# A change to a kernel

A Trainium2 kernel in raw Bass. Each change is traced through the code before it is run; then its result is given, and at the end why.

## The inputs

From the reference program:

~~~python
kernel_name = 'mk_macaron_d1_jaxref_r8_6ac093'
~~~

The reference program's inputs, by name, type and shape:

~~~text
L0_attn_x: float32 [1, 2048, 256]
L0_attn_ln1_w: float32 [256]
L0_attn_ln1_b: float32 [256]
L0_attn_ln2_w: float32 [256]
L0_attn_ln2_b: float32 [256]
L0_attn_time_decay: float32 [256]
L0_attn_time_first: float32 [256]
L0_attn_tmk: float32 [256]
L0_attn_tmv: float32 [256]
L0_attn_tmr: float32 [256]
L0_attn_Wk: float32 [256, 256]
L0_attn_Wv: float32 [256, 256]
L0_attn_Wr: float32 [256, 256]
L0_attn_Wo: float32 [256, 256]
L0_attn_cmk: float32 [256]
L0_attn_cmr: float32 [256]
L0_attn_Wck: float32 [1024, 256]
L0_attn_Wcv: float32 [256, 1024]
L0_attn_Wcr: float32 [256, 256]
L0_ffn_lut: float32 [16]
L0_ffn_gate_idx: int32 [688, 256]
L0_ffn_up_idx: int32 [688, 256]
L0_ffn_down_idx: int32 [256, 688]
~~~

## The kernel

This version passes the check below. Parts that the changes do not touch are left out, as marked.

~~~python
from contextlib import ExitStack
import concourse.bass as bass
from concourse import mybir
P = 128
F32 = mybir.dt.float32
F32R = mybir.dt.float32r
I32 = mybir.dt.int32
ALU = mybir.AluOpType
ACT = mybir.ActivationFunctionType
T, C, I, H = 2048, 256, 688, 1024
EPS = 1e-5
NEG_INF = -1e38
CT = 256
NC = T // CT
TT = CT // P
KC = C // P
W = TT * C
IP = 3
KI = 2 * IP
IPAD = KI * P
ILAST = I - (KI - 1) * P
KH = H // P
HP = KH // 2
HID = KH + 2
LUT = 16
PARAMS = ["ln1_w", "ln1_b", "ln2_w", "ln2_b", "time_decay", "time_first", "tmk", "tmv", "tmr", "cmk", "cmr"]
SQUARE = ["Wk", "Wv", "Wr", "Wo", "Wcr"]
LOOP0, LOOP1 = 4, NC
def need(eng, sem, value):
    if isinstance(value, int) and value <= 0:
        return
    eng.wait_ge(sem, value)
def upto(per, index, count):
    if isinstance(count, int) and count <= 0:
        return 0
    return per * (count - 1) + index + 1
def build(nc, x, params, lut, idx_gate, idx_up, idx_down, square, wck, wcv, out):
    with ExitStack() as ctx:
        def sb(name, shape, dt=F32):
            return ctx.enter_context(nc.sbuf_tensor(name, [P, *shape], dt))
        def sem(name):
            return ctx.enter_context(nc.semaphore(name))
        gu = [[ctx.enter_context(nc.psum_tensor(f"gu{i}{j}", [P, 2, CT], F32)) for j in range(2)] for i in range(2)]
        bankA = ctx.enter_context(nc.psum_tensor("bankA", [P, 2, CT], F32))
        bankB = ctx.enter_context(nc.psum_tensor("bankB", [P, 2, CT], F32))
        bankC = ctx.enter_context(nc.psum_tensor("bankC", [P, 2, CT], F32))
        bankT = ctx.enter_context(nc.psum_tensor("bankT", [P, 2, CT], F32))
# ... lines 48 to 50 left out
        w_sq = [sb(f"w_sq{s}", [len(SQUARE), KC, C], F32R) for s in ("_hi", "_lo")]
# ... lines 52 to 60 left out
        mhalf, eps, minus = sb("mhalf", [TT]), sb("eps", [TT]), sb("minus", [TT])
        x_in = sb("x_in", [TT, C])
        z03_tok = sb("z03_tok", [TT, C])
        z12_tok = sb("z12_tok", [TT, C])
        z0 = [sb(f"z0{s}", [KC, CT], F32R) for s in ("_hi", "_lo")]
# ... lines 66 to 69 left out
        EARLY = len(SQUARE) * W + KC * H + KH * C + W
        with nc.sbuf_tensor("early", [P, EARLY], F32) as early:
            pass
        mix = [sb(f"mix{s}", [3, KC, CT], F32R) for s in ("_hi", "_lo")]
        cmix = [sb(f"cmix{s}", [2, KC, CT], F32R) for s in ("_hi", "_lo")]
        att = [sb(f"att{s}", [KC, CT], F32R) for s in ("_hi", "_lo")]
        z3 = [sb(f"z3{s}", [KC, CT], F32R) for s in ("_hi", "_lo")]
        st6 = sb("st6", [4, TT, 6])
        mv = sb("mv", [4, TT, 2])
        veps = sb("veps", [4, TT])
        rstd = sb("rstd", [4, TT])
        nbias = sb("nbias", [4, TT])
        nmean = sb("nmean", [4, TT])
        veps2, scale2, shift2 = (sb(n, [2, TT]) for n in ("veps2", "scale2", "shift2"))
        DECODE = 2 * KC * I + KI * C + 2 * 8 * W
        region = sb("region", [DECODE])
        at = [0]
        def take(*shape):
            n = 1
            for s in shape:
                n *= s
            v = region[:, at[0]:at[0] + n]
            at[0] += n
            if len(shape) == 2:
                v = v.rearrange("p (a b) -> p a b", a=shape[0])
            if len(shape) == 3:
                v = v.rearrange("p (a b c) -> p a b c", a=shape[0], b=shape[1])
            return v
# ... lines 98 to 111 left out
        er = take(KC, CT)
        kv_m = take(KC, CT)
        n1 = take(KC, CT)
        n2 = take(KC, CT)
# ... lines 116 to 119 left out
        th = take(TT, C)
# ... lines 121 to 129 left out
        s_x, s_out = sem("s_x"), sem("s_out")
        g_ident, g_clear, g_leaf, g_wlo = (sem(f"g_{n}") for n in ("ident", "clear", "leaf", "wlo"))
        v_init, v_clear, v_lutd, v_bit, v_mask, v_sel, v_raw = (sem(f"v_{n}") for n in ("init", "clear", "lutd", "bit", "mask", "sel", "raw"))
# ... lines 133 to 138 left out
        a_zh = {k: sem(f"a_zh{k}") for k in (0, 3)}
        v_zl = {k: sem(f"v_zl{k}") for k in (0, 3)}
        p_t = [sem(f"p_t{k}") for k in range(4)]
        p_gu, a_sil, v_h, a_hh, g_hl = ([sem(f"{n}{s}") for s in "AC"] for n in ("p_gu", "a_sil", "v_h", "a_hh", "g_hl"))
        p_dn = [sem(f"p_dn{s}") for s in "AC"]
        v_x1, v_out = sem("v_x1"), sem("v_out")
        a_cy1, a_xn1, v_dx1 = sem("a_cy1"), sem("a_xn1"), sem("v_dx1")
        v_xm, a_xmh, v_xml = sem("v_xm"), sem("a_xmh"), sem("v_xml")
        p_k, p_v, p_r = sem("p_k"), sem("p_v"), sem("p_r")
        v_cyw, v_pp, v_ng, a_er, a_re, a_ex = (sem(n) for n in ("v_cyw", "v_pp", "v_ng", "a_er", "a_re", "a_ex"))
        v_m, v_ab, v_n1, v_n2, g_d1, v_n, g_dn, v_de, v_rc, v_at, v_atl = (
            sem(n) for n in ("v_m", "v_ab", "v_n1", "v_n2", "g_d1", "v_n", "g_dn", "v_de", "v_rc", "v_at", "v_atl"))
        a_ath = sem("a_ath")
        p_wo, v_x2 = sem("p_wo"), sem("v_x2")
        a_cy2, a_xn2, v_dx2 = sem("a_cy2"), sem("a_xn2"), sem("v_dx2")
        v_cm, a_cmh, v_cml = sem("v_cm"), sem("a_cmh"), sem("v_cml")
        p_cr, a_th = sem("p_cr"), sem("a_th")
        p_ck, a_rl, v_h2, a_h2h, g_h2l = (sem(n) for n in ("p_ck", "a_rl", "v_h2", "a_h2h", "g_h2l"))
        p_cv, v_t3, v_x3 = sem("p_cv"), sem("v_t3"), sem("v_x3")
        def pcol(name, k):
            return par[:, PARAMS.index(name), k:k + 1]
        def flat(t):
            return t[:].rearrange("p a b -> p (a b)") if len(t.shape) == 3 else t
        def ck_bank(p):
            return gu[BANKS[TILES.index(("M", p))]][p % 2]
        TILES = [("M", 0), ("M", 1), ("M", 2), ("M", 3), ("A", 0), ("A", 1), ("A", 2), ("C", 0), ("C", 1), ("C", 2)]
        BANKS = [0, 0, 1, 1, 0, 1, 0, 1, 0, 1]
        SLOTS = [i % 2 for i in range(len(TILES))]
        PLACES = [1, 2, 3, 4, 0, 1, 2, 3, 4, 0]
        LAG = {"A": 0, "M": 2, "C": 2}
        def hid_at(stage, k):
            return 2 * PLACES[TILES.index((stage, k // 2))] + k % 2
        def hid_pair(tile):
            q = 2 * PLACES[TILES.index(tile)]
            return slice(q, q + 2)
        def last_user(slot_of, tile, it):
            i = TILES.index(tile)
            for back, js in ((0, range(i - 1, -1, -1)), (1, range(len(TILES) - 1, -1, -1))):
                for j in js:
                    c = it - back - LAG[TILES[j][0]]
                    there = 0 <= c < NC if isinstance(c, int) else True
                    if slot_of[j] == slot_of[i] and there:
                        return TILES[j], c
            return None
        product_of = {"A": v_h[0], "C": v_h[1], "M": v_h2}
        lo_of = {"A": g_hl[0], "C": g_hl[1], "M": g_h2l}
        def wait_slot(eng, slot_of, tile, it, sem_of):
            before = last_user(slot_of, tile, it)
            if before is not None:
                (stage, p), c = before
                need(eng, sem_of[stage], upto(HP if stage == "M" else IP, p, c + 1))
# ... lines 190 to 197 left out
        NSL, NGU = len(slices), 2 * IP
        ACT_LEAVES = 4
# ... lines 200 to 202 left out
        NRAW = len(raws)
        def two(t, cols):
            return t[:, 0:2 * cols].rearrange("p (k c) -> p k c", k=2)
        block = ctx.enter_context(nc.Block())
        @block.sync
        def _(sp):
            sp.dma_start(lutb[:], lut).then_inc(l_lut, 16)
            def load_x(a):
                need(sp, v_x1, a)
                sp.dma_start(x_in[:], x[bass.ds(a * CT, CT), :].rearrange("(t p) c -> p t c", p=P)).then_inc(s_x, 16)
            for p in range(IP):
                c0, c1 = p * 2 * P, min((p + 1) * 2 * P, I)
# ... lines 215 to 228 left out
            def store(d):
                sp.wait_ge(v_out, d + 1)
                sp.dma_start(out[bass.ds(d * CT, CT), :].rearrange("(t p) c -> p t c", p=P), out_sb).then_inc(s_out, 16)
            for a in range(1, LOOP0):
# ... lines 233 to 241 left out
        def _(pe):
            def product(parts, lo_waits, terms):
                for half in range(2):
                    if half == 1:
                        for s, v in lo_waits:
                            pe.wait_ge(s, v)
                    for n, (o, weight, acts, stationary) in enumerate(terms):
                        for w, x in (((0, 0), (1, 0)) if half == 0 else ((0, 1),)):
                            l, m = (weight[w], acts[x]) if stationary == "weight" else (acts[x], weight[w])
                            first = half == 0 and n == 0 and w == 0 and parts[0]
                            last = half == 1 and n == len(terms) - 1 and parts[1]
                            mm = pe.matmul(o, l, m, start=first, stop=last, skip_group_check=True)
                return mm
            def feat(bank, weight, cols, acts):
                return [(bank[:, i, :], [u[:, k, c0:c0 + P] for u in weight], [h[:, k, :] for h in acts], "weight")
                        for i, c0 in enumerate(cols) for k in range(KC)]
            def tok(bank, weight, acts, tiles):
                return [(bank[:, t, :], [u[:, kw, :] for u in weight], [h[:, ka, t * P:(t + 1) * P] for h in acts], "acts")
                        for kw, ka in tiles for t in range(TT)]
            def transposes(k, c, src, free_sem, free_count):
                pe.wait_ge(a_z[k], c + 1)
                need(pe, free_sem, free_count)
                for t in range(TT):
                    for f in range(KC):
                        mm = pe.transpose(bankT[:, f, t * P:(t + 1) * P], src[:, t, f * P:(f + 1) * P], ident[:])
                mm.then_inc(p_t[k], 1)
            def kvr(b):
                for j, (bank, done, free_sem, count) in enumerate((
                        (bankA, p_k, a_th, b),
                        (bankB, p_v, v_x1, b + 1),
                        (bankC, p_r, v_out, b - 1))):
                    pe.wait_ge(a_xmh, upto(3, j, b + 1))
                    need(pe, free_sem, count)
                    product((True, True), [(v_xml, upto(3, j, b + 1))],
                            feat(bank, [w[:, j] for w in w_sq], (0, P), [h[:, j] for h in mix])).then_inc(done, 1)
            def cv(c, free_sem, count):
                pe.wait_ge(free_sem, count)
                for g in range(HP):
                    pe.wait_ge(a_h2h, upto(HP, g, c + 1))
                    mm = product((g == 0, g == HP - 1), [(g_h2l, upto(HP, g, c + 1))],
                                 tok(bankA, w_cv, hid, [(k, hid_at("M", k)) for k in (2 * g, 2 * g + 1)]))
                mm.then_inc(p_cv, 1)
            def gate_up(tile, c, it):
                s, p = "AC".index(tile[0]), tile[1]
                bank, z = gu[BANKS[TILES.index(tile)]], (z0, z3)[s]
                wait_slot(pe, BANKS, tile, it, product_of)
                for m, w in enumerate((w_gate, w_up)):
                    lo_waits = [(v_zl[(0, 3)[s]], c + 1)] if p == 0 and m == 0 else []
                    mm = product((True, True), lo_waits, feat(bank[m], w, (2 * p * P, (2 * p + 1) * P), z))
                mm.then_inc(p_gu[s], 1)
            def down(s, c, bank, pairs):
                for p in pairs:
                    pe.wait_ge(a_hh[s], upto(IP, p, c + 1))
                    mm = product((p == 0, p == IP - 1), [(g_hl[s], upto(IP, p, c + 1))],
                                 tok(bank, w_down, hid, [(k, hid_at("AC"[s], k)) for k in (2 * p, 2 * p + 1)]))
                if pairs[-1] == IP - 1:
                    mm.then_inc(p_dn[s], 1)
            def att_out(b, free_sem, count):
                pe.wait_ge(a_ath, b + 1)
                pe.wait_ge(free_sem, count)
                product((True, True), [(v_atl, b + 1)], tok(bankA, [w[:, 3] for w in w_sq], att, [(k, k) for k in range(KC)])
                        ).then_inc(p_wo, 1)
            def cr(c):
                pe.wait_ge(a_cmh, upto(2, 0, c + 1))
                pe.wait_ge(v_x2, c + 1)
                product((True, True), [(v_cml, upto(2, 0, c + 1))],
                        tok(bankA, [w[:, 4] for w in w_sq], [h[:, 0] for h in cmix], [(k, k) for k in range(KC)])
                        ).then_inc(p_cr, 1)
            def ck(c, g, it):
                if g == 0:
                    pe.wait_ge(a_cmh, upto(2, 1, c + 1))
                if g % 2 == 0:
                    wait_slot(pe, BANKS, ("M", g), it, product_of)
                product((True, True), [(v_cml, upto(2, 1, c + 1))] if g == 0 else [],
                        feat(ck_bank(g), w_ck, (2 * g * P, (2 * g + 1) * P), [h[:, 1] for h in cmix])).then_inc(p_ck, 1)
            def iteration(it, A, B, C_, D):
                a, b, c, d = it, it - 1, it - 2, it - 3
                if D:
                    pe.wait_ge(a_er, c + 1 if C_ else NC)
                    down(1, d, bankC, (0, 1))
                if B:
                    transposes(1, b, z12_tok, *((a_xn2, c + 1) if C_ else (a_xn2, 0)))
                if D:
                    down(1, d, bankC, (2,))
                if A:
                    transposes(0, a, z03_tok, a_xn1, b + 1)
                if C_:
                    cr(c)
                    for g in range(HP):
                        ck(c, g, it)
                if A:
                    if A and not B:
                        pe.wait_ge(a_whi, 2)
                        pe.wait_ge(g_wlo, 2)
                    pe.wait_ge(a_zh[0], a + 1)
                    gate_up(("A", 0), a, it)
                if B:
                    if B and not C_:
                        pe.wait_ge(v_raw, NRAW)
                    kvr(b)
                if C_:
                    cv(c, *((v_ng, b + 1) if B else (a_th, c + 1)))
                if A:
                    for p in (1, 2):
                        if A and not B:
                            pe.wait_ge(a_whi, 2 * p + 2)
                            pe.wait_ge(g_wlo, 2 * p + 2)
                        gate_up(("A", p), a, it)
                if C_:
                    transposes(3, c, z03_tok, *((v_zl[0], a + 1) if A else (a_xn1, NC) if B else (a_xn2, NC)))
                if A:
                    if B:
                        pe.wait_ge(v_n2, b + 1)
                    else:
                        pe.wait_ge(a_whi, NSL)
                        pe.wait_ge(g_wlo, NSL)
                    down(0, a, bankB, (0, 1))
                if C_:
                    pe.wait_ge(a_zh[3], c + 1)
                    gate_up(("C", 0), c, it)
                if A:
# ... lines 363 to 381 left out
        def _(act):
            def split_hi(dst, src):
                return act.copy(dst, src)
            def decode(n0, n1):
                def hi_of(n):
                    act.wait_ge(v_sel, 3 * (n + 1))
                    split_hi(slices[n][1], two(leaves[n % 2][:, 0], slices[n][3])).then_inc(a_whi, 1)
                for n in range(n0, n1):
                    cols = slices[n][3]
                    act.wait_ge(v_bit, n + 1)
                    need(act, g_wlo, n - 1)
                    for j in range(ACT_LEAVES):
                        ins = act.activation(leaves[n % 2][:, j, 0:2 * cols], bit0[n % 2][:, 0:2 * cols], ACT.Identity,
                                             bias=lutb[:, 2 * j:2 * j + 1], scale=lutd[:, j:j + 1])
                    ins.then_inc(a_leaf, 1)
                    if n > n0:
                        hi_of(n - 1)
                hi_of(n1 - 1)
            def split_raws():
                act.wait_ge(l_raw, 16 * NRAW)
                for raw, hi, _ in raws:
                    split_hi(hi, raw).then_inc(a_raw, 1)
            def normalise(k, c, dst, src, free):
                act.wait_ge(g_rs[k], c + 1)
                for s, v in free:
                    need(act, s, v)
                scale, shift = (rstd[:, k], nbias[:, k]) if k != 1 else (scale2[:, 1], shift2[:, 1])
                for t in range(TT):
                    ins = act.activation(dst[:, t, :], src[:, t, :], ACT.Identity, bias=shift[:, t:t + 1],
                                         scale=scale[:, t:t + 1])
                ins.then_inc(a_z[k], 1)
            def affine(k, c, xn, cy, done, wn, bn, free):
                for s, v in free:
                    need(act, s, v)
                act.copy(xn[:, :, 0:1], xn[:, :, CT:CT + 1]).then_inc(cy, 1)
                act.wait_ge(p_t[k], c + 1)
                act.wait_ge(cy, c + 1)
                for f in range(KC):
                    ins = act.activation(xn[:, f, 1:CT + 1], bankT[:, f, :], ACT.Identity, bias=pcol(bn, f), scale=pcol(wn, f))
                ins.then_inc(done, 1)
            def iteration(it, A, B, C_, D):
                a, b, c, d = it, it - 1, it - 2, it - 3
# ... lines 424 to 428 left out
                    normalise(1, b, z12_tok, x1, [(p_t[2], c + 1)])
                if C_:
                    mix_hi(cmix, c, 0, 2, v_cm, a_cmh, p_cr, c)
                if A:
                    normalise(0, a, z03_tok, x_in, [(p_t[3], d + 1)])
                if B:
                    affine(1, b, xn1, a_cy1, a_xn1, "ln1_w", "ln1_b", [(v_xm, upto(3, 2, b))])
                if C_:
                    mix_hi(cmix, c, 1, 2, v_cm, a_cmh, p_ck, HP * c)
                if A:
                    act.wait_ge(p_t[0], a + 1)
                    need(act, p_gu[0], upto(IP, IP - 1, a))
                    split_hi(z0[0][:], bankT[:]).then_inc(a_zh[0], 1)
                if C_:
                    act.wait_ge(p_cr, c + 1)
                    need(act, v_x3, c)
                    act.activation(th, bankA[:], ACT.Tanh, scale=0.5).then_inc(a_th, 1)
                if A and not B:
                    decode(0, NGU)
                if C_:
                    relu(c, 0, it)
                if B:
                    mix_hi(mix, b, 0, 3, v_xm, a_xmh, p_k, b)
                free = [(p_dn[0], b + 1 if B else NC), (p_dn[1], d + 1)]
                if C_:
                    relu(c, 1, it)
                    hidden_hi(("M", 0), c, free)
                if B:
                    mix_hi(mix, b, 1, 3, v_xm, a_xmh, p_v, b)
                if C_:
                    relu(c, 2, it)
                    hidden_hi(("M", 1), c, free)
                if B:
                    mix_hi(mix, b, 2, 3, v_xm, a_xmh, p_r, b)
                if C_:
                    relu(c, 3, it)
                    hidden_hi(("M", 2), c, free)
                    hidden_hi(("M", 3), c, free)
                if A:
                    silu(("A", 0), a, it)
                    hidden_hi(("A", 0), a, [(p_dn[1], d + 1)])
                if B:
                    act.wait_ge(v_ng, b + 1)
                    need(act, g_dn, b)
                    act.activation(ex[:, 0], ng, ACT.Relu, scale=-1.0)
                    act.activation(ex[:, 1], ng, ACT.Relu).then_inc(a_re, 1)
                    act.wait_ge(a_re, 2 * b + 1)
                    act.activation(ex[:, 0:2], ex[:, 0:2], ACT.Exp, scale=-1.0).then_inc(a_ex, 1)
                    for f in range(KC):
                        act.activation(ex[:, 2, f], ng[:, f], ACT.Relu, bias=upw[:, f:f + 1], scale=-1.0)
                        ins = act.activation(ex[:, 3, f], ng[:, f], ACT.Relu, bias=nupw[:, f:f + 1])
                    ins.then_inc(a_re, 1)
                    act.wait_ge(a_re, 2 * b + 2)
                    act.activation(ex[:, 2:4], ex[:, 2:4], ACT.Exp, scale=-1.0).then_inc(a_ex, 1)
                    act.wait_ge(p_r, b + 1)
                    need(act, v_de, b)
                    act.activation(flat(er), flat(bankC), ACT.Exp, scale=-1.0).then_inc(a_er, 1)
                free = [(p_cv, c + 1)] if C_ else [(p_dn[0], a)]
                if A:
                    silu(("A", 1), a, it)
                if C_:
                    normalise(3, c, z03_tok, x3, [(p_t[0], a + 1) if A else (p_t[3], c)])
                if A:
                    hidden_hi(("A", 1), a, free)
                    if A and not B:
                        decode(NGU, NSL)
                    silu(("A", 2), a, it)
                if C_:
                    act.wait_ge(p_t[3], c + 1)
                    need(act, p_gu[1], upto(IP, IP - 1, c))
                    split_hi(z3[0][:], bankT[:]).then_inc(a_zh[3], 1)
                if A:
                    hidden_hi(("A", 2), a, free)
                    if A and not B:
                        split_raws()
                if B:
                    act.wait_ge(v_at, b + 1)
                    need(act, p_wo, b)
                    split_hi(att[0][:], n1).then_inc(a_ath, 1)
                if C_:
                    silu(("C", 0), c, it)
# ... lines 510 to 513 left out
                if C_:
                    hidden_hi(("C", 1), c, free)
                    silu(("C", 2), c, it)
            def mix_hi(operand, c, j, per, ready, done, free_sem, count):
                act.wait_ge(ready, upto(per, j, c + 1))
                need(act, free_sem, count)
                split_hi(operand[0][:, j], xm3(j % 2)).then_inc(done, 1)
            def silu(tile, c, it):
                s, i = "AC".index(tile[0]), TILES.index(tile)
                act.wait_ge(p_gu[s], upto(IP, tile[1], c + 1))
                wait_slot(act, SLOTS, tile, it, product_of)
                act.activation(sil[:, SLOTS[i]], flat(gu[BANKS[i]][0]), ACT.Silu).then_inc(a_sil[s], 1)
            def relu(c, g, it):
                act.wait_ge(p_ck, upto(HP, g, c + 1))
                wait_slot(act, SLOTS, ("M", g), it, product_of)
                act.activation(sil[:, SLOTS[TILES.index(("M", g))]], flat(ck_bank(g)), ACT.Relu).then_inc(a_rl, 1)
            def hidden_hi(tile, c, free):
                stage, p = tile
                per, ready, done = {"A": (IP, v_h[0], a_hh[0]), "C": (IP, v_h[1], a_hh[1]), "M": (HP, v_h2, a_h2h)}[stage]
                act.wait_ge(ready, upto(per, p, c + 1))
                for fs, fv in free:
                    need(act, fs, fv)
                whole = hval[:, SLOTS[TILES.index(tile)]].rearrange("p (a b) -> p a b", a=2)
                split_hi(hid[0][:, hid_pair(tile)], whole).then_inc(done, 1)
            def xm3(j):
                return xm[:, j].rearrange("p (a b) -> p a b", a=2)
            act.wait_ge(l_par, 16)
            act.activation(wdec[:], par[:, PARAMS.index("time_decay"), :], ACT.Exp).then_inc(a_dec, 1)
            act.wait_ge(l_lut, 16)
            act.wait_ge(v_lutd, 1)
# ... lines 544 to 555 left out
        def _(dve):
            def lo(dst, whole, hi):
                return dve.tensor_tensor(dst, whole, hi.bitcast(F32), ALU.subtract)
            def prologue():
                dve.wait_ge(l_lut, 16)
                dve.tensor_tensor(lutd[:], lutb[:, 1:LUT:2], lutb[:, 0:LUT:2], ALU.subtract).then_inc(v_lutd, 1)
                dve.wait_ge(g_ident, 2)
            def constants():
                dve.wait_ge(a_dec, 1)
                dve.tensor_scalar(wdec[:], wdec[:], -1.0, None, ALU.mult).then_inc(v_init, 1)
                dve.wait_ge(v_init, 1)
                dve.tensor_tensor(upw[:], wdec[:], par[:, PARAMS.index("time_first"), :], ALU.add).then_inc(v_init, 1)
                dve.wait_ge(v_init, 2)
                dve.tensor_scalar(nupw[:], upw[:], -1.0, None, ALU.mult).then_inc(v_init, 1)
            def decode(n0, n1):
                def bit(n):
                    idx, _, _, cols, loaded = slices[n]
                    dve.wait_ge(loaded, 32)
                    need(dve, a_leaf, n - 1)
                    need(dve, g_leaf, n - 1)
                    dve.tensor_scalar(two(bit0[n % 2], cols), idx, 1, None, ALU.bitwise_and).then_inc(v_bit, 1)
                bit(n0)
                for n in range(n0, n1):
                    idx, _, _, cols, _ = slices[n]
                    if n + 1 < n1:
                        bit(n + 1)
                    tree = leaves[n % 2]
                    for lev in range(3):
                        m = 3 * n + lev
                        need(dve, v_sel, m)
                        dve.tensor_scalar(two(mask, cols), idx, 2 << lev, None, ALU.bitwise_and).then_inc(v_mask, 1)
                        dve.wait_ge(v_mask, m + 1)
                        if lev == 0:
                            dve.wait_ge(a_leaf, n + 1)
                            dve.wait_ge(g_leaf, n + 1)
                        st = 1 << lev
                        dve.copy_predicated(tree[:, 0:8:2 * st, 0:2 * cols],
                                            mask[:, 0:2 * cols].unsqueeze(1).to_broadcast([P, 4 >> lev, 2 * cols]),
                                            tree[:, st:8:2 * st, 0:2 * cols]).then_inc(v_sel, 1)
            def split_raws():
                for n, (raw, hi, lo_) in enumerate(raws):
                    dve.wait_ge(a_raw, n + 1)
                    lo(lo_, raw, hi).then_inc(v_raw, 1)
            def clear():
                dve.wait_ge(a_whi, NSL)
                dve.wait_ge(g_wlo, NSL)
                dve.memset(xn1[:, :, CT:CT + 1], 0.0)
                dve.memset(xn2[:, :, CT:CT + 1], 0.0)
                dve.memset(state[:, 0, :, CT:CT + 1], NEG_INF)
                dve.memset(state[:, 1:3, :, CT:CT + 1], 0.0).then_inc(v_clear, 1)
                dve.wait_ge(v_clear, 1)
            def stats(k, c, src):
                for t in range(TT):
                    ins = dve.bn_stats(st6[:, k, t, :], src[:, t, :])
                ins.then_inc(v_st[k], 1)
                dve.wait_ge(g_ident, 2)
                dve.wait_ge(v_st[k], c + 1)
                need(dve, g_rs[k], c)
                for t in range(TT):
                    ins = dve.bn_aggr(mv[:, k, t, :], st6[:, k, t, :])
                ins.then_inc(v_mv[k], 1)
            def product(tile, c, it):
                s, i = "AC".index(tile[0]), TILES.index(tile)
                dve.wait_ge(a_sil[s], upto(IP, tile[1], c + 1))
                wait_slot(dve, SLOTS, tile, it, lo_of)
                dve.tensor_tensor(hval[:, SLOTS[i]], sil[:, SLOTS[i]], flat(gu[BANKS[i]][1]), ALU.mult).then_inc(v_h[s], 1)
            def relu_square(c, g, it):
                q = SLOTS[TILES.index(("M", g))]
                dve.wait_ge(a_rl, upto(HP, g, c + 1))
                wait_slot(dve, SLOTS, ("M", g), it, lo_of)
                dve.tensor_tensor(hval[:, q], sil[:, q], flat(ck_bank(g)), ALU.mult).then_inc(v_h2, 1)
            def wkv_state(b):
                dve.tensor_copy(state[:, :, :, 0:1], state[:, :, :, CT:CT + 1]).then_inc(v_cyw, 1)
                dve.wait_ge(v_cyw, b + 1)
                dve.wait_ge(p_k, b + 1)
                for f in range(KC):
                    ins = dve.tensor_tensor_scan(state[:, 0, f, 1:CT + 1], wdec[:, f:f + 1].to_broadcast([P, CT]), bankA[:, f, :],
                                                 state[:, 0, f, 0:1], ALU.add, ALU.max)
                ins.then_inc(v_pp, 1)
                dve.wait_ge(v_pp, b + 1)
                need(dve, a_re, 2 * b)
                for f in range(KC):
                    ins = dve.scalar_tensor_tensor(ng[:, f], state[:, 0, f, 0:CT], wdec[:, f:f + 1], bankA[:, f, :],
                                                   ALU.add, ALU.subtract)
                ins.then_inc(v_ng, 1)
            def wkv_scans(b):
                dve.wait_ge(a_ex, 2 * b + 1)
                dve.wait_ge(p_v, b + 1)
                need(dve, v_at, b)
                dve.tensor_tensor(kv_m, ex[:, 1], bankB[:], ALU.mult).then_inc(v_m, 1)
                dve.wait_ge(v_m, b + 1)
                for f in range(KC):
                    for j, add in ((1, kv_m[:, f]), (2, ex[:, 1, f])):
                        ins = dve.tensor_tensor_scan(state[:, j, f, 1:CT + 1], ex[:, 0, f], add, state[:, j, f, 0:1],
                                                     ALU.mult, ALU.add)
                ins.then_inc(v_ab, 1)
            def wkv_new(b):
                dve.wait_ge(a_ex, 2 * b + 2)
                need(dve, v_atl, b)
                need(dve, a_ath, b)
                dve.tensor_tensor(n2, ex[:, 3], bankB[:], ALU.mult).then_inc(v_n2, 1)
            def wkv_sums(b):
                dve.wait_ge(v_ab, b + 1)
                dve.tensor_tensor(n1, ex[:, 2], state[:, 1, :, 0:CT], ALU.mult).then_inc(v_n1, 1)
                dve.wait_ge(v_n1, b + 1)
                dve.tensor_tensor(n1, n1, n2, ALU.add).then_inc(v_n, 1)
            def wkv_ratio(b):
                dve.wait_ge(g_dn, b + 1)
                dve.wait_ge(v_n, b + 1)
                dve.scalar_tensor_tensor(n2, er, 1.0, kv_m, ALU.add, ALU.mult).then_inc(v_de, 1)
                dve.wait_ge(v_de, b + 1)
                dve.reciprocal(kv_m, n2).then_inc(v_rc, 1)
                dve.wait_ge(v_rc, b + 1)
                dve.tensor_tensor(n1, n1, kv_m, ALU.mult).then_inc(v_at, 1)
            def mix_whole(src, j, name, free, done):
                for s, v in free:
                    need(dve, s, v)
                for f in range(KC):
                    ins = dve.scalar_tensor_tensor(xm[:, j % 2, f * CT:(f + 1) * CT], dx[:, f], pcol(name, f),
                                                   src[:, f, 0:CT], ALU.mult, ALU.add)
                ins.then_inc(done, 1)
            def mix_lo(operand, c, j, per, whole, hi, done):
                dve.wait_ge(whole, upto(per, j, c + 1))
                dve.wait_ge(hi, upto(per, j, c + 1))
                lo(operand[1][:, j], xm[:, j % 2].rearrange("p (a b) -> p a b", a=2), operand[0][:, j]).then_inc(done, 1)
            def cmix_whole(c, j):
                n = upto(3, 2 - j, c + 1)
                mix_whole(xn2, j, ("cmr", "cmk")[j], [(v_xml, n), (a_xmh, n)], v_cm)
            def tmix_whole(b, j):
                if j < 2:
                    free = [(v_cml, upto(2, j, b)), (a_cmh, upto(2, j, b))]
                else:
                    free = [(v_xml, upto(3, 0, b + 1)), (a_xmh, upto(3, 0, b + 1))]
                mix_whole(xn1, j, ("tmk", "tmv", "tmr")[j], free, v_xm)
            def iteration(it, A, B, C_, D):
                a, b, c, d = it, it - 1, it - 2, it - 3
                if D:
                    product(("C", 2), d, it - 1)
                if A:
                    dve.wait_ge(s_x, 16 * (a + 1))
                    stats(0, a, x_in)
                if C_:
                    dve.wait_ge(a_xn2, c + 1)
                    need(dve, v_xm, upto(3, 2, c + 1))
                    dve.tensor_tensor(dx, xn2[:, :, 1:CT + 1], xn2[:, :, 0:CT], ALU.subtract).then_inc(v_dx2, 1)
                    dve.wait_ge(v_dx2, c + 1)
                    cmix_whole(c, 0)
                    cmix_whole(c, 1)
                    mix_lo(cmix, c, 0, 2, v_cm, a_cmh, v_cml)
                if D:
                    dve.wait_ge(p_dn[1], d + 1)
                    need(dve, s_out, 16 * d)
                    dve.scalar_tensor_tensor(out_sb, bankC[:], 0.5, x3, ALU.mult, ALU.add).then_inc(v_out, 1)
                if A:
                    dve.wait_ge(a_zh[0], a + 1)
                    lo(z0[1][:], bankT[:], z0[0][:]).then_inc(v_zl[0], 1)
                if C_:
                    mix_lo(cmix, c, 1, 2, v_cm, a_cmh, v_cml)
                if A and not B:
                    decode(0, NGU)
                if B:
                    dve.wait_ge(a_xn1, b + 1)
                    need(dve, v_cm, upto(2, 1, b))
                    dve.tensor_tensor(dx, xn1[:, :, 1:CT + 1], xn1[:, :, 0:CT], ALU.subtract).then_inc(v_dx1, 1)
                    dve.wait_ge(v_dx1, b + 1)
                    tmix_whole(b, 0)
                if C_:
                    relu_square(c, 0, it)
                if B:
                    tmix_whole(b, 1)
                    mix_lo(mix, b, 0, 3, v_xm, a_xmh, v_xml)
                if C_:
                    relu_square(c, 1, it)
                if B:
                    mix_lo(mix, b, 1, 3, v_xm, a_xmh, v_xml)
                    tmix_whole(b, 2)
                if C_:
                    relu_square(c, 2, it)
                if B:
                    mix_lo(mix, b, 2, 3, v_xm, a_xmh, v_xml)
                if C_:
                    relu_square(c, 3, it)
                if A:
                    product(("A", 0), a, it)
                if B:
                    wkv_state(b)
                    wkv_scans(b)
                if C_:
                    dve.wait_ge(p_cv, c + 1)
                    dve.scalar_tensor_tensor(th, th, 1.0, bankA[:], ALU.add, ALU.mult).then_inc(v_t3, 1)
                    dve.wait_ge(v_t3, c + 1)
                    dve.wait_ge(g_x12, c + 1)
                    need(dve, v_out, d + 1)
                    dve.scalar_tensor_tensor(x3, th, 0.5, x12, ALU.mult, ALU.add).then_inc(v_x3, 1)
                    dve.wait_ge(v_x3, c + 1)
                    stats(3, c, x3)
                if B:
                    wkv_new(b)
                if A:
                    product(("A", 1), a, it)
                    if A and not B:
                        decode(NGU, NSL)
                if B:
                    wkv_sums(b)
                if A:
                    product(("A", 2), a, it)
                    if A and not B:
                        split_raws()
                if C_:
                    dve.wait_ge(a_zh[3], c + 1)
                    lo(z3[1][:], bankT[:], z3[0][:]).then_inc(v_zl[3], 1)
                if B:
                    wkv_ratio(b)
                    dve.wait_ge(a_ath, b + 1)
                    lo(att[1][:], n1, att[0][:]).then_inc(v_atl, 1)
                if A:
                    dve.wait_ge(p_dn[0], a + 1)
                    need(dve, g_x1k, b + 1)
                    need(dve, a_z[1], b + 1)
                    dve.scalar_tensor_tensor(x1[:], bankB[:], 0.5, x_in[:], ALU.mult, ALU.add).then_inc(v_x1, 1)
                    dve.wait_ge(v_x1, a + 1)
                    stats(1, a, x1)
                if C_:
                    product(("C", 0), c, it)
                if B:
                    dve.wait_ge(p_wo, b + 1)
                    dve.wait_ge(g_y, b + 1)
                    need(dve, g_x12, c + 1)
                    dve.tensor_tensor(x2, bankA[:], y, ALU.add).then_inc(v_x2, 1)
                    dve.wait_ge(v_x2, b + 1)
                    stats(2, b, x2)
# ... lines 787 to 801 left out
        def _(pool):
            def rsqrt(k, c):
                pool.wait_ge(v_mv[k], c + 1)
                need(pool, a_z[k], c)
                pool.tensor_tensor(veps[:, k], mv[:, k, :, 1], eps[:], ALU.add).then_inc(g_ve[k], 1)
                pool.tensor_tensor(nmean[:, k], mv[:, k, :, 0], minus[:], ALU.mult).then_inc(g_mr[k], 1)
                pool.wait_ge(g_ve[k], c + 1)
                pool.tensor_tensor(rstd[:, k], veps[:, k], mhalf[:], ALU.pow).then_inc(g_pw[k], 1)
                pool.wait_ge(g_pw[k], c + 1)
                pool.wait_ge(g_mr[k], c + 1)
                pool.tensor_tensor(nbias[:, k], nmean[:, k], rstd[:, k], ALU.mult).then_inc(g_rs[k], 1)
            def rsqrt_double(c):
                var, mean = mv[:, 1, :, 1], mv[:, 1, :, 0]
                pool.wait_ge(v_mv[1], c + 1)
                need(pool, a_z[1], c)
                need(pool, g_y, c)
                pool.tensor_tensor(veps2[:, 0], var, eps[:], ALU.add).then_inc(g_ve[1], 1)
                pool.tensor_tensor(nmean[:, 1], mean, minus[:], ALU.mult).then_inc(g_mr[1], 1)
                pool.wait_ge(g_ve[1], 3 * c + 1)
                pool.tensor_tensor(veps2[:, 1], veps2[:, 0], eps[:], ALU.mult).then_inc(g_ve[1], 1)
                pool.wait_ge(g_ve[1], 3 * c + 2)
                pool.tensor_tensor(veps2[:, 1], veps2[:, 1], var, ALU.add).then_inc(g_ve[1], 1)
                pool.wait_ge(g_ve[1], 3 * c + 3)
                pool.tensor_tensor(scale2[:], veps2[:], mhalf[:].unsqueeze(1).to_broadcast([P, 2, TT]), ALU.pow).then_inc(g_pw[1], 1)
                pool.wait_ge(g_pw[1], c + 1)
                pool.wait_ge(g_mr[1], c + 1)
                pool.tensor_tensor(shift2[:], scale2[:], nmean[:, 1:2].to_broadcast([P, 2, TT]), ALU.mult).then_inc(g_rs[1], 1)
            def hidden_lo(tile, c):
                stage, p = tile
                per, ready, done = {"A": (IP, a_hh[0], g_hl[0]), "C": (IP, a_hh[1], g_hl[1]), "M": (HP, a_h2h, g_h2l)}[stage]
                pool.wait_ge(ready, upto(per, p, c + 1))
                whole = hval[:, SLOTS[TILES.index(tile)]].rearrange("p (a b) -> p a b", a=2)
                pool.tensor_tensor(hid[1][:, hid_pair(tile)], whole, hid[0][:, hid_pair(tile)].bitcast(F32),
                                   ALU.subtract).then_inc(done, 1)
            def decode(n0, n1):
                def lo_of_slice(n):
                    _, hi, lo_, cols, _ = slices[n]
                    pool.wait_ge(a_whi, n + 1)
                    pool.tensor_tensor(lo_, two(leaves[n % 2][:, 0], cols), hi.bitcast(F32), ALU.subtract).then_inc(g_wlo, 1)
                for n in range(n0, n1):
                    cols = slices[n][3]
                    pool.wait_ge(v_bit, n + 1)
                    need(pool, a_whi, n - 1)
                    for j in range(ACT_LEAVES, 8):
                        ins = pool.tensor_scalar(leaves[n % 2][:, j, 0:2 * cols], bit0[n % 2][:, 0:2 * cols],
                                                 lutd[:, j:j + 1], lutb[:, 2 * j:2 * j + 1], ALU.mult, ALU.add)
                    ins.then_inc(g_leaf, 1)
                    if n > n0:
                        lo_of_slice(n - 1)
                lo_of_slice(n1 - 1)
            def iteration(it, A, B, C_, D):
                a, b, c, d = it, it - 1, it - 2, it - 3
                if D:
                    hidden_lo(("C", 2), d)
                if A:
                    rsqrt(0, a)
                    if A and not B:
                        decode(0, NGU)
                if C_:
                    for g in range(HP):
                        hidden_lo(("M", g), c)
                if A:
                    hidden_lo(("A", 0), a)
                if C_:
                    pool.wait_ge(v_x2, c + 1)
                    need(pool, v_x3, c)
                    pool.tensor_tensor(x12, x2, x1k, ALU.add).then_inc(g_x12, 1)
                if B:
                    before = c + 1 if isinstance(it, int) else pool.snap(c + 1)
                    pool.wait_ge(g_ident, 2)
                    need(pool, g_x12, before)
                    pool.tensor_scalar(x1k, x1[:], 1.0, 0.0, ALU.mult, ALU.add).then_inc(g_x1k, 1)
                    pool.wait_ge(g_ident, 2)
                    need(pool, v_x2, before)
                    for t in range(TT):
                        ins = pool.tensor_scalar(y[:, t], x1[:, t], scale2[:, 0, t:t + 1], shift2[:, 0, t:t + 1],
                                                 ALU.mult, ALU.add)
                    ins.then_inc(g_y, 1)
                    pool.wait_ge(v_ab, b + 1)
                    pool.wait_ge(a_ex, 2 * b + 2)
                    pool.tensor_tensor(kv_m, ex[:, 2], state[:, 2, :, 0:CT], ALU.mult).then_inc(g_d1, 1)
                    pool.wait_ge(g_d1, b + 1)
                    pool.tensor_tensor(kv_m, kv_m, ex[:, 3], ALU.add).then_inc(g_dn, 1)
                if C_:
                    rsqrt(3, c)
                if A:
                    hidden_lo(("A", 1), a)
                    if A and not B:
                        decode(NGU, NSL)
                    hidden_lo(("A", 2), a)
                if C_:
                    hidden_lo(("C", 0), c)
                if B:
                    rsqrt(2, b)
                if A:
                    rsqrt_double(a)
                if C_:
                    hidden_lo(("C", 1), c)
# ... lines 900 to 922 left out
def kernel(**inputs):
# ... lines 924 to 926 left out
    def tiles(w):
        r, c = w.shape
        return np.ascontiguousarray(w.reshape(r // P, P, c).transpose(1, 0, 2))
    def get(name):
        return np.asarray(inputs["L0_" + name])
# ... lines 932 to 944 left out
    args = [nc.dram_tensor(n, a.shape, mybir.dt.from_np(a.dtype), kind="ExternalInput").ap() for n, a in arrays.items()]
    out = nc.dram_tensor("out", (T, C), F32, kind="ExternalOutput").ap()
# ... lines 947 to 950 left out
~~~

## The check

Each version is built for the chip and then run in the instruction-level simulator with its race detector on. The run must end, and the outputs must be finite and agree with the reference within bounds. A version can fail by a data race, a semaphore race, a deadlock, NaN or inf, wrong values, a read of memory that it has not written, or a refusal by the build. The simulator fills memory that was never written with NaN and refuses most reads of bytes that still belong to an earlier tile. The race detector takes semaphore waits and drains, with what follows from them, as order. Queue order serves between TensorE's matmuls and transposes, except in the row-tile case below; on another engine it does not order a compute instruction's write after an earlier compute instruction's read, whatever the distance. It also counts as data races, when nothing orders them, two engines on one PSUM bank and 32-partition quadrant, reads included; two matmuls from different row tiles of one tiling mode into one bank and quadrant; and two Pool instructions in which different Q7 cores both read or both write the same 16 partitions, the cores being counted from each operand's start partition. A wait on an engine's compute instruction covers its earlier compute instructions. Most reads of SBUF or PSUM bytes last written under another tensor's name are refused, padding included.

## Change 1, to the kernel above

~~~diff
--- before.py
+++ after.py
@@ -79,6 +79,7 @@
         veps = sb("veps", [4, TT])
         rstd = sb("rstd", [4, TT])
         nbias = sb("nbias", [4, TT])
+        warm = sb("warm", [TT])
         nmean = sb("nmean", [4, TT])
         veps2, scale2, shift2 = (sb(n, [2, TT]) for n in ("veps2", "scale2", "shift2"))
         DECODE = 2 * KC * I + KI * C + 2 * 8 * W
@@ -265,15 +266,15 @@
                     for f in range(KC):
                         mm = pe.transpose(bankT[:, f, t * P:(t + 1) * P], src[:, t, f * P:(f + 1) * P], ident[:])
                 mm.then_inc(p_t[k], 1)
-            def kvr(b):
-                for j, (bank, done, free_sem, count) in enumerate((
-                        (bankA, p_k, a_th, b),
-                        (bankB, p_v, v_x1, b + 1),
-                        (bankC, p_r, v_out, b - 1))):
-                    pe.wait_ge(a_xmh, upto(3, j, b + 1))
-                    need(pe, free_sem, count)
-                    product((True, True), [(v_xml, upto(3, j, b + 1))],
-                            feat(bank, [w[:, j] for w in w_sq], (0, P), [h[:, j] for h in mix])).then_inc(done, 1)
+            def time_mix(b, j):
+                bank, done, free_sem, count = (
+                    (bankA, p_k, a_th, b),
+                    (bankB, p_v, v_x1, b + 1),
+                    (bankC, p_r, v_out, b - 1))[j]
+                pe.wait_ge(a_xmh, upto(3, j, b + 1))
+                need(pe, free_sem, count)
+                product((True, True), [(v_xml, upto(3, j, b + 1))],
+                        feat(bank, [w[:, j] for w in w_sq], (0, P), [h[:, j] for h in mix])).then_inc(done, 1)
             def cv(c, free_sem, count):
                 pe.wait_ge(free_sem, count)
                 for g in range(HP):
@@ -319,16 +320,23 @@
                 if D:
                     pe.wait_ge(a_er, c + 1 if C_ else NC)
                     down(1, d, bankC, (0, 1))
-                if B:
-                    transposes(1, b, z12_tok, *((a_xn2, c + 1) if C_ else (a_xn2, 0)))
                 if D:
                     down(1, d, bankC, (2,))
+                if B:
+                    transposes(1, b, z12_tok, a_xn2, c + 1)
+                if C_:
+                    cr(c)
+                    ck(c, 0, it)
+                    ck(c, 1, it)
                 if A:
                     transposes(0, a, z03_tok, a_xn1, b + 1)
                 if C_:
-                    cr(c)
-                    for g in range(HP):
-                        ck(c, g, it)
+                    ck(c, 2, it)
+                    ck(c, 3, it)
+                if B:
+                    if B and not C_:
+                        pe.wait_ge(v_raw, NRAW)
+                    time_mix(b, 0)
                 if A:
                     if A and not B:
                         pe.wait_ge(a_whi, 2)
@@ -336,9 +344,8 @@
                     pe.wait_ge(a_zh[0], a + 1)
                     gate_up(("A", 0), a, it)
                 if B:
-                    if B and not C_:
-                        pe.wait_ge(v_raw, NRAW)
-                    kvr(b)
+                    time_mix(b, 1)
+                    time_mix(b, 2)
                 if C_:
                     cv(c, *((v_ng, b + 1) if B else (a_th, c + 1)))
                 if A:
@@ -435,24 +442,24 @@
                     affine(1, b, xn1, a_cy1, a_xn1, "ln1_w", "ln1_b", [(v_xm, upto(3, 2, b))])
                 if C_:
                     mix_hi(cmix, c, 1, 2, v_cm, a_cmh, p_ck, HP * c)
+                if C_:
+                    act.wait_ge(p_cr, c + 1)
+                    need(act, v_x3, c)
+                    act.activation(th, bankA[:], ACT.Tanh, scale=0.5).then_inc(a_th, 1)
+                if C_:
+                    relu(c, 0, it)
+                if B:
+                    mix_hi(mix, b, 0, 3, v_xm, a_xmh, p_k, b)
+                free = [(p_dn[0], b + 1 if B else NC), (p_dn[1], d + 1)]
+                if C_:
+                    relu(c, 1, it)
+                    hidden_hi(("M", 0), c, free)
                 if A:
                     act.wait_ge(p_t[0], a + 1)
                     need(act, p_gu[0], upto(IP, IP - 1, a))
                     split_hi(z0[0][:], bankT[:]).then_inc(a_zh[0], 1)
-                if C_:
-                    act.wait_ge(p_cr, c + 1)
-                    need(act, v_x3, c)
-                    act.activation(th, bankA[:], ACT.Tanh, scale=0.5).then_inc(a_th, 1)
                 if A and not B:
                     decode(0, NGU)
-                if C_:
-                    relu(c, 0, it)
-                if B:
-                    mix_hi(mix, b, 0, 3, v_xm, a_xmh, p_k, b)
-                free = [(p_dn[0], b + 1 if B else NC), (p_dn[1], d + 1)]
-                if C_:
-                    relu(c, 1, it)
-                    hidden_hi(("M", 0), c, free)
                 if B:
                     mix_hi(mix, b, 1, 3, v_xm, a_xmh, p_v, b)
                 if C_:
@@ -464,10 +471,8 @@
                     relu(c, 3, it)
                     hidden_hi(("M", 2), c, free)
                     hidden_hi(("M", 3), c, free)
-                if A:
-                    silu(("A", 0), a, it)
-                    hidden_hi(("A", 0), a, [(p_dn[1], d + 1)])
-                if B:
+                if B:
+                    act.activation(warm[:], mhalf[:], ACT.Exp)
                     act.wait_ge(v_ng, b + 1)
                     need(act, g_dn, b)
                     act.activation(ex[:, 0], ng, ACT.Relu, scale=-1.0)
@@ -485,6 +490,8 @@
                     act.activation(flat(er), flat(bankC), ACT.Exp, scale=-1.0).then_inc(a_er, 1)
                 free = [(p_cv, c + 1)] if C_ else [(p_dn[0], a)]
                 if A:
+                    silu(("A", 0), a, it)
+                    hidden_hi(("A", 0), a, [(p_dn[1], d + 1)])
                     silu(("A", 1), a, it)
                 if C_:
                     normalise(3, c, z03_tok, x3, [(p_t[0], a + 1) if A else (p_t[3], c)])
@@ -659,13 +666,15 @@
                 dve.tensor_tensor(n1, ex[:, 2], state[:, 1, :, 0:CT], ALU.mult).then_inc(v_n1, 1)
                 dve.wait_ge(v_n1, b + 1)
                 dve.tensor_tensor(n1, n1, n2, ALU.add).then_inc(v_n, 1)
+            def wkv_sigmoid(b):
+                dve.wait_ge(v_n, b + 1)
+                dve.wait_ge(g_dn, b + 1)
+                dve.scalar_tensor_tensor(n2, er, 1.0, kv_m, ALU.add, ALU.mult).then_inc(v_de, 1)
+            def wkv_reciprocal(b, f):
+                dve.wait_ge(v_de, b + 1)
+                dve.reciprocal(kv_m[:, f], n2[:, f]).then_inc(v_rc, 1)
             def wkv_ratio(b):
-                dve.wait_ge(g_dn, b + 1)
-                dve.wait_ge(v_n, b + 1)
-                dve.scalar_tensor_tensor(n2, er, 1.0, kv_m, ALU.add, ALU.mult).then_inc(v_de, 1)
-                dve.wait_ge(v_de, b + 1)
-                dve.reciprocal(kv_m, n2).then_inc(v_rc, 1)
-                dve.wait_ge(v_rc, b + 1)
+                dve.wait_ge(v_rc, KC * (b + 1))
                 dve.tensor_tensor(n1, n1, kv_m, ALU.mult).then_inc(v_at, 1)
             def mix_whole(src, j, name, free, done):
                 for s, v in free:
@@ -691,9 +700,6 @@
                 a, b, c, d = it, it - 1, it - 2, it - 3
                 if D:
                     product(("C", 2), d, it - 1)
-                if A:
-                    dve.wait_ge(s_x, 16 * (a + 1))
-                    stats(0, a, x_in)
                 if C_:
                     dve.wait_ge(a_xn2, c + 1)
                     need(dve, v_xm, upto(3, 2, c + 1))
@@ -702,17 +708,15 @@
                     cmix_whole(c, 0)
                     cmix_whole(c, 1)
                     mix_lo(cmix, c, 0, 2, v_cm, a_cmh, v_cml)
+                if A:
+                    dve.wait_ge(s_x, 16 * (a + 1))
+                    stats(0, a, x_in)
                 if D:
                     dve.wait_ge(p_dn[1], d + 1)
                     need(dve, s_out, 16 * d)
                     dve.scalar_tensor_tensor(out_sb, bankC[:], 0.5, x3, ALU.mult, ALU.add).then_inc(v_out, 1)
-                if A:
-                    dve.wait_ge(a_zh[0], a + 1)
-                    lo(z0[1][:], bankT[:], z0[0][:]).then_inc(v_zl[0], 1)
                 if C_:
                     mix_lo(cmix, c, 1, 2, v_cm, a_cmh, v_cml)
-                if A and not B:
-                    decode(0, NGU)
                 if B:
                     dve.wait_ge(a_xn1, b + 1)
                     need(dve, v_cm, upto(2, 1, b))
@@ -726,6 +730,11 @@
                     mix_lo(mix, b, 0, 3, v_xm, a_xmh, v_xml)
                 if C_:
                     relu_square(c, 1, it)
+                if A:
+                    dve.wait_ge(a_zh[0], a + 1)
+                    lo(z0[1][:], bankT[:], z0[0][:]).then_inc(v_zl[0], 1)
+                if A and not B:
+                    decode(0, NGU)
                 if B:
                     mix_lo(mix, b, 1, 3, v_xm, a_xmh, v_xml)
                     tmix_whole(b, 2)
@@ -735,11 +744,15 @@
                     mix_lo(mix, b, 2, 3, v_xm, a_xmh, v_xml)
                 if C_:
                     relu_square(c, 3, it)
-                if A:
-                    product(("A", 0), a, it)
                 if B:
                     wkv_state(b)
                     wkv_scans(b)
+                    wkv_new(b)
+                    wkv_sums(b)
+                if A:
+                    product(("A", 0), a, it)
+                if B:
+                    wkv_sigmoid(b)
                 if C_:
                     dve.wait_ge(p_cv, c + 1)
                     dve.scalar_tensor_tensor(th, th, 1.0, bankA[:], ALU.add, ALU.mult).then_inc(v_t3, 1)
@@ -749,22 +762,21 @@
                     dve.scalar_tensor_tensor(x3, th, 0.5, x12, ALU.mult, ALU.add).then_inc(v_x3, 1)
                     dve.wait_ge(v_x3, c + 1)
                     stats(3, c, x3)
-                if B:
-                    wkv_new(b)
                 if A:
                     product(("A", 1), a, it)
-                    if A and not B:
-                        decode(NGU, NSL)
-                if B:
-                    wkv_sums(b)
+                if A and not B:
+                    decode(NGU, NSL)
+                if B:
+                    wkv_reciprocal(b, 0)
                 if A:
                     product(("A", 2), a, it)
-                    if A and not B:
-                        split_raws()
+                if A and not B:
+                    split_raws()
                 if C_:
                     dve.wait_ge(a_zh[3], c + 1)
                     lo(z3[1][:], bankT[:], z3[0][:]).then_inc(v_zl[3], 1)
                 if B:
+                    wkv_reciprocal(b, 1)
                     wkv_ratio(b)
                     dve.wait_ge(a_ath, b + 1)
                     lo(att[1][:], n1, att[0][:]).then_inc(v_atl, 1)
@@ -860,8 +872,6 @@
                 if C_:
                     for g in range(HP):
                         hidden_lo(("M", g), c)
-                if A:
-                    hidden_lo(("A", 0), a)
                 if C_:
                     pool.wait_ge(v_x2, c + 1)
                     need(pool, v_x3, c)
@@ -882,12 +892,15 @@
                     pool.tensor_tensor(kv_m, ex[:, 2], state[:, 2, :, 0:CT], ALU.mult).then_inc(g_d1, 1)
                     pool.wait_ge(g_d1, b + 1)
                     pool.tensor_tensor(kv_m, kv_m, ex[:, 3], ALU.add).then_inc(g_dn, 1)
+                if A:
+                    hidden_lo(("A", 0), a)
                 if C_:
                     rsqrt(3, c)
                 if A:
                     hidden_lo(("A", 1), a)
-                    if A and not B:
-                        decode(NGU, NSL)
+                if A and not B:
+                    decode(NGU, NSL)
+                if A:
                     hidden_lo(("A", 2), a)
                 if C_:
                     hidden_lo(("C", 0), c)
~~~

### Trace

1. The hunks in order.
   - New SBUF tensor `warm` [P, TT].
   - PE `kvr` split into `time_mix(b, j)`, same banks (A, B, C) and semaphores.
   - PE iteration: `down(1, d, bankC, (2,))` before `transposes(1, ...)`; `cr`, `ck` 0 and 1 before `transposes(0, ...)`; `time_mix(b, 0)` before `gate_up(("A", 0))`; 1 and 2 after it.
   - ACT: tanh, relu 0, mix 0, relu 1 and hidden M0 before the z0 split; `warm` activation added; silu/hidden A0 moved after the `er` exponential.
   - DVE: `wkv_ratio` split into `wkv_sigmoid`, `wkv_reciprocal(b, f)` and the rest; `v_rc` now counts KC per chunk. `stats(0)`, the z0 low part, `wkv_new`, `wkv_sums`, `product(("A", 0))` and `decode(0, NGU)` move.
   - Pool: `hidden_lo(("A", 0))` moves after the `g_dn` instruction; a decode condition is re-indented.

2. `warm` is TT = 2 floats, 8 bytes, so growth is small. The instruction is `act.activation(warm[:], mhalf[:], ACT.Exp)`, SBUF to SBUF, legal on ScalarE. Who writes `mhalf`? The setup is left out, but Pool's pow reads it before `g_rs`, and `normalise` on ACT waits `g_rs[k]` before `warm` is reached in any trip with B. Is the rewrite of `warm` at the next chunk ordered? Between the two stands `act.wait_ge(a_re, 2 * b + 1)`, whose increment comes from a later ACT instruction, and such a wait covers earlier ones. Nothing reads `warm`.

3. PE `transposes(1, b, z12_tok, a_xn2, c + 1)`: at it=1, c=-1 and the count is 0, so `need` returns, as the old `(a_xn2, 0)` did. At it=5 the count is 4, met by chunk 3's affine. With `down(..., (2,))` now ahead, could transposes(1) be starved? It needs ACT's `hidden_hi` of C2 and Pool's `hidden_lo(("C", 2), d)`, first on Pool. DVE begins with `product(("C", 2), d, it - 1)`. None of these printed steps waits for `p_t[1]`. ACT's own `hidden_hi` of C2 is left out, so its exact place is not confirmed.

4. PE and ACT around z0 at it=4 (a=4, b=3, c=2, d=1). PE runs cr, ck0, ck1, then transposes(0) waiting `a_xn1` 4. ACT does normalise(0) and affine(1) before tanh, so `a_xn1` arrives without help from transposes(0). ACT then waits `p_cr`, `p_ck` for 0 and 1, all issued before transposes(0), and only then `p_t[0]`. DVE's `stats(0)` now follows `mix_lo(cmix, c, 0, ...)`, which waits `a_cmh` for j=0; ACT issues that before `normalise(0, ...)`. No cycle forms.

5. bankA under the new order. `time_mix(b, 0)` waits `a_th` b = 3, which is the tanh of chunk 2, reader of cr's result. `cv` then waits `v_ng` b+1, after both the scan and the subtraction have read bankA. bankB still waits `v_x1` b+1 and bankC `v_out` b-1. At it=1, `pe.wait_ge(v_raw, NRAW)` still stands before the first square weights are used. The bank uses remain separated.

6. gu banks and slots. `gate_up(("A", 0))` finds M1 as last user of bank 0 and waits `v_h2` upto(4, 1, c+1), the product `relu_square(c, 1)`. DVE runs that before the z0 low part, and the gate product waits `v_zl[0]` only in its second half; both are reachable. `ck(2)` finds C2 of chunk d: `v_h[1]` upto(3, 2, d+1), from the start of DVE's trip. bankT is rewritten by transposes(3) only after `v_zl[0]` a+1.

7. Cycle test for the WKV part at it=4. DVE: state, scans (`a_ex` 2b+1 = 7), `wkv_new` (`a_ex` 8), sums, product A0, sigmoid. ACT: four relu/exp groups needing `v_ng`, then `er` needing `p_r` 4, then silu A0. PE reaches time_mix 2 after gate_up A0, needing nothing from product A0. Pool reaches `g_dn` from `v_ab` and `a_ex`, then hidden_lo A0. `product(("A", 2))`, slot 0, waits `g_hl[0]` of A0, which Pool delivers after `g_dn`; ACT's hidden_hi A0 needs product A0, already issued. No deadlock here.

8. `n1`, `n2`, `kv_m`. `wkv_new` waits `v_atl` b and `a_ath` b before n2 and so before the rewrite of n1. The add waits `v_n1`, whose instruction follows the n2 write on the same engine. `wkv_sigmoid` overwrites n2 after `v_n` b+1. Each `wkv_reciprocal` waits `v_de` b+1, which ends the sigmoid's read of kv_m. `v_rc` gets KC = 2 increments per chunk, and `KC * (b + 1)` asks for exactly those: 2, 4, ..., 16.

9. Who orders the read of `er`? The writer is ACT: `act.activation(flat(er), flat(bankC), ACT.Exp, scale=-1.0).then_inc(a_er, 1)`. The reader is DVE: `dve.scalar_tensor_tensor(n2, er, 1.0, kv_m, ...)`. DVE waits on `a_er` in no printed helper that precedes it. The sigmoid's own waits are `v_n` (DVE itself) and `g_dn` (Pool). Pool's chain waits `v_ab` b+1 and `a_ex` 2b+2, and the ACT instruction giving `a_ex` 2b+2 stands before the `er` exponential. So neither wait covers `er`.

10. With A present, another wait helps. `product(("A", 0), a, it)` waits `a_sil[0]` upto(3, 0, a+1); at it=4 that is 13. silu A0 now sits after `er` on ACT, so the wait covers the write. This holds for it=1 to 7.

11. The drain trip it=8: a=8 is beyond NC=8, while b=7, c=6, d=5 are valid. PE's `(a_xn1, NC) if B` branch for A absent shows that this trip is built. DVE's product A0 is skipped, leaving
   - `wkv_sums(7)`
   - `wkv_sigmoid(7)`: waits `v_n` 8, `g_dn` 8, then reads `er`.

   Could an earlier DVE wait in this trip cover it? The last ACT ones are `a_rl` for the relus, `a_re` 14, `a_ex` 15 and 16 and `a_ath` 7, all before `er` on ACT. `p_k` and `p_v` come from PE before `p_r`. ACT meanwhile must still pass `act.wait_ge(p_r, b + 1)`. Before the change, this read followed `dve.wait_ge(a_zh[3], c + 1)`, whose ACT producer is after `er`; that wait now comes after the sigmoid. The C_ block's `p_cv` wait is also later. Nothing orders write and read of `er` for b=7.

12. The reverse direction is held by `need(act, v_de, b)`: at b=7 it wants 7, the previous chunk's sigmoid, so only the RAW side is open. The `att` low part, x1 and x2 waits keep their places. Pool's re-indented decode runs at it=0 only, between hidden_lo A1 and A2, as before.

13. Weighing. No deadlock, space or operand fault appears in the printed lines, and the `v_rc` counts agree. The missing order on `er` at it=8 is certain on every schedule for a detector that goes by waits: ScalarE writes, VectorE reads, and no wait connects them. Stale values could follow from it too, but the race is met first. The forecast is a data race on `er` in the first trip without A.

Verdict before the run: it fails with a data race (chance of passing: 5 in 100).

### Result

The version failed with a data race.

~~~text
RaceCondition: Single-core race (core 0)
READ(region) without proper synchronization with prior op WRITE(region) which is Activation instruction #446, but this READ is only synchronized with Activation instructions through #445.
Prior Instruction I-3127 : ACT Activation wait:S[v_de]>=7 out=[dt.float32@region_set+6666:[[12480, 128], [1, 512]]] in=[dt.float32@bankC_set:[[512, 128], [1, 512]], 0, -1, 0] func=ActivationFunctionType.Exp  update:S[a_er]++1
Current Instruction I-4188 : DVE TensorScalarPtr wait:S[g_dn]>=8 out=[dt.float32@region_set+8202:[[12480, 128], [1, 512]]] in=[dt.float32@region_set+6666:[[12480, 128], [1, 512]], 1, dt.float32@region_set+7178:[[12480, 128], [1, 512]]] op0=AluOpType.add reverse0=False op1=AluOpType.mult reverse1=False apply_transpose=False is_tensor_scalar_addr=False is_scalar_tensor_tensor=True is_tensor_tensor_scan=False negate_second_output=False  update:S[v_de]++1
~~~

## Trying a fix

Steps 9 and 11 found this fault. ACT I-3127, with `update:S[a_er]++1`, writes `er` at region+6666; DVE I-4188, waiting `S[g_dn]>=8`, reads it, ordered only through Activation #445, not #446. The sigmoid must wait for `a_er` itself, whichever stages are present.

~~~diff
--- before.py
+++ after.py
@@ -668,4 +668,5 @@
                 dve.tensor_tensor(n1, n1, n2, ALU.add).then_inc(v_n, 1)
             def wkv_sigmoid(b):
+                dve.wait_ge(a_er, b + 1)
                 dve.wait_ge(v_n, b + 1)
                 dve.wait_ge(g_dn, b + 1)
~~~

At b=7 the new wait asks `a_er` for 8, the increment of the write itself. The exponential needs `p_r` 8 and the earlier `v_de` 7, neither of which comes from this sigmoid, so no cycle arises. The next `a_er` increment waits `v_de` 8 and so follows the wait. With A present, `product(("A", 0))` already waited past `er`. What remains is a second fault in the rest of the drain, partly in left-out lines; the printed waits there hold. Chance of passing: 90 in 100.

The patched version passed the check.

The run confirms that the added wait cures the race on `er`; the patched version was not run on a chip. It adds no order beyond this read's need: with A present, `product(("A", 0), a, it)` has already waited past `er`. A wait before the call, only in trips without A, would also do. The forecast's "The next `a_er` increment waits `v_de` 8" is false: b=7 is the last chunk, so no such increment exists.

## Why change 1 failed

The check's rule decides: only semaphore waits and drains, with what follows from them, order two engines here. Before the change the same read stood after `dve.wait_ge(a_zh[3], c + 1)`, whose producer follows `er` on ScalarE. A chip would be exposed too: the architecture page of the Trainium skill calls unsynchronised concurrent access to one memory a real hazard, and the write may still be waiting for `p_r`.

The trace in hindsight. Steps 9 to 11 decided it, and they hold: `g_dn` stops short of `er`, `a_sil[0]` covers trips 1 to 7, and it=8 is bare. Step 3 left the place of ScalarE's `hidden_hi` of C2 open and relied on chunk 3's affine, whose place no printed line shows. Step 2 inferred, with the setup left out, that `mhalf` is written before `warm` reads it. The patched version keeps all of these lines and passes, so none of them gives a fault in the check; their exact places stay unprinted. The same pass supports the closings of steps 4 to 8 on deadlock, banks and the `v_rc` count, and no second fault appeared.

To carry over. When a consumer is moved ahead of other blocks in a software-pipelined loop, list the waits it used to inherit from them and test each in the fill and drain trips, where the stage that supplies the replacement wait may be absent.
